# A change to a kernel

A Trainium2 kernel in raw Bass. Each change is traced through the code before it is run; then its result is given, and at the end why.

## The inputs

The reference program's inputs, by name, type and shape:

~~~text
x: float32 [16, 128, 512]
ctx_1024: float32 [16, 2048, 512]
L0_xattn_Wq: float32 [512, 512]
L0_xattn_bq: float32 [512]
L0_xattn_Wk: float32 [512, 32]
L0_xattn_bk: float32 [32]
L0_xattn_Wv: float32 [512, 32]
L0_xattn_bv: float32 [32]
L0_xattn_Wo: float32 [512, 512]
L0_xattn_bo: float32 [512]
L0_attn_Ww: float32 [512, 512]
L0_attn_Wr: float32 [512, 512]
L0_attn_decay: float32 [4]
L0_attn_log_alpha: float32 [4]
L0_ffn_Wg: float32 [512, 16]
L0_ffn_w1: float32 [16, 512, 2048]
L0_ffn_w2: float32 [16, 2048, 512]
~~~

## The kernel

This version passes the check below. Parts that the changes do not touch are left out, as marked.

~~~python
from contextlib import ExitStack
import numpy as np
import concourse.bass as bass
from concourse import mybir
F32, F32R, U32 = mybir.dt.float32, mybir.dt.float32r, mybir.dt.uint32
ALU, ACT, AX = mybir.AluOpType, mybir.ActivationFunctionType, mybir.AxisListType
P = 128
B, S, D = 16, 2048, 512
NH, HD = 16, 32
DC = D // P
KB = S // P
HG = NH // 4
DH = 4
CH = 64
E, F = 16, 2048
FT = F // P
CAP = (B * P + E - 1) // E
ROWS = E * CAP
EPS = 1e-5
SCALE = float(HD) ** -0.5
C_IDENT, C_UPPER, C_PAIR, C_PAIR_T, C_ONES, C_DUMP, C_LEVEL = range(7)
NCONST = C_LEVEL + 6
C_EXPO, C_EXPO_I = NCONST, NCONST + 1
NF, NHI, NL = 2, 4, 4
T0, TSTEP = 13.7, 2.25
MAX_AFTER, EXP_AFTER, LOW_AFTER = 0.4, 0.2, 0.6
LAG = 2.4
UNITS = HG * KB
class Lane:
    def __init__(self, sem):
        self.sem, self.per, self.n = sem, None, 0
class Stage:
    def __init__(self, name, lanes, events, clock=0.0):
        self.name, self.lanes, self.events, self.t, self.steps = name, lanes, events, clock, []
    def at(self, t):
        assert t >= self.t - 1e-9, (self.name, self.t, t)
        self.t = t
    def step(self, eng, fn, name=None, after=(), lane=None, by=1):
        if lane is None:
            lane = self.lanes[(self.name, eng)]
        if name is not None:
            lane.n += by
            assert name not in self.events, name
            self.events[name] = (lane, lane.n)
        self.steps.append((self.t, eng, fn, name is not None and (lane, by), tuple(after)))
    def stretch(self, end):
        self.steps = [(s[0] * end / self.t,) + s[1:] for s in self.steps]
    def dma(self, eng, fn, name, lane, after=()):
        self.step(eng, fn, name, after, lane, 16)
def issue(e, eng, parts, events, bases=None):
    merged = sorted(((s[0], n, j, s, b) for n, (st, b) in enumerate(parts)
                     for j, s in enumerate(st.steps)), key=lambda m: m[:3])
    for _, _, _, (_, on, fn, mark, after), b in merged:
        if on != eng:
            continue
        need = {}
        for a in after:
            name, ago = a if isinstance(a, tuple) else (a, 0)
            lane, k = events[name]
            if not isinstance(b, int) or b >= ago:
                off = b if isinstance(b, int) else b[1]
                need[lane] = max(need.get(lane, -10**6), (off - ago) * lane.per + k)
        for lane, n in need.items():
            if not isinstance(b, int):
                if lane not in bases:
                    bases[lane] = e.snap(b[0] * lane.per)
                n = bases[lane] + n
            e.wait_ge(lane.sem, n)
        ins = fn(e, b if isinstance(b, int) else b[0] + b[1])
        if mark:
            ins.then_inc(mark[0].sem, mark[1])
def first_pipeline(nc, T, keep):
    with ExitStack() as ctx:
        def sb(name, shape, dt=F32):
            return ctx.enter_context(nc.sbuf_tensor(name, shape, dt))
        def lane(name):
            return Lane(ctx.enter_context(nc.semaphore(name)))
        bank = [ctx.enter_context(nc.psum_tensor(f"bank{i}", [P, 512], F32)) for i in range(8)]
        A_BANK, B_BANK, PV_BANK, T_BANK, KV_BANK, POST = bank[0:2], bank[2:4], bank[4], bank[5], bank[6], bank[7]
        cst = sb("cst", [P, NCONST, P])
        ident = cst[:, C_IDENT, :]
        iota = sb("iota", [P, E])
        wq, wo, ww, wr = (sb(n, [P, DC, D]) for n in ("wq", "wo", "ww", "wr"))
        wkv2 = sb("wkv2", [P, DC, 4 * HD], F32R)
        wg = sb("wg", [P, DC, E])
        bq, bo, bkv = sb("bq", [P, D]), sb("bo", [P, D]), sb("bkv", [2 * HD, 1])
        decay, lalpha = sb("decay", [P, DH]), sb("lalpha", [P, DH])
        logg, alpha, gamma = sb("logg", [P, DH]), sb("alpha", [P, DH]), sb("gamma", [P, DH])
        decT, decI, dec1 = (sb(n, [P, DH, P]) for n in ("decT", "decI", "dec1"))
        mhalf, eps = sb("mhalf", [P, DH]), sb("eps", [P, 1])
        pad_dve, pad_pool = sb("pad_dve", [P, 1]), sb("pad_pool", [P, 1])
        cx = [sb(f"cx{c}", [P, 4, D]) for c in range(4)]
        cxh, cxl = sb("cxh", [P, DC, 512], F32R), sb("cxl", [P, DC, 512], F32R)
        kvlow, kvs = sb("kvlow", [2 * HD, 512]), sb("kvs", [P, 512])
        v3 = [sb(f"v3{i}", [P, KB, 2 * HD + 1], F32R) for i in range(2)]
# ... lines 96 to 107 left out
        mrow = [sb(f"mrow{i}", [4, P], F32R) for i in range(2)]
        rsum = sb("rsum", [P, 4])
        att = [sb(f"att{i}", [P, D]) for i in range(2)]
        xr, x1, xn2, x12, rk, V, Y, x2, xn3, turned = (
            sb(n, [P, D]) for n in ("xr", "x1", "xn2", "x12", "rk", "V", "Y", "x2", "xn3", "turned"))
        XT, MT, X, IT, Vn = xr, x1, xn2, rk, Y
        oT1 = xn2T = oT2 = xn3T = turned
        wkv = V[:, 0:2 * HD * DC].rearrange("p (c n) -> p c n", c=DC)
        expo = Y[:, 0:2 * P].rearrange("p (k t) -> p k t", k=2)
        rkT = sb("rkT", [P, DH, P + 1])
        st2, mv2, rs2 = sb("st2", [P, 6]), sb("mv2", [P, 2]), sb("rs2", [P, 2])
        st3, mv3, rs3 = sb("st3", [P, 6]), sb("mv3", [P, 2]), sb("rs3", [P, 2])
        ss, rn = sb("ss", [P, DH]), sb("rn", [P, DH])
        lg, eg, oh, oh2 = (sb(n, [P, E]) for n in ("lg", "eg", "oh", "oh2"))
        before = sb("before", [P, E])
        sc = sb("sc", [P, 12])
        sidx = sb("sidx", [P, 1], U32)
        gidx_all, gate_all = keep
        lanes = {(s, e): lane(f"{s}_{e}") for s in ("prep", "attn", "tail", "max", "post") for e in ("pe", "dve", "act", "pool")}
        L_ctx = [lane(f"ctx_in{c}") for c in range(4)]
        L_x, L_xr, L_x2, L_scat = lane("x_in"), lane("xr_in"), lane("x2_out"), lane("scatter_out")
        L_mrow = [lane(f"mrow_dma{g}") for g in range(HG)]
        ev = {}
        def aggregate(e, out, in_):
            e.memset(pad_dve[:], 0.0)
            return e.bn_aggr(out, in_)
        def scatter(e):
            e.tensor_tensor(pad_pool[:], mhalf[:, 0:1], mhalf[:, 0:1], ALU.mult)
            return e.indirect_dma_start(
                out=T["disp"][:], out_offset=bass.IndirectOffsetOnAxis(ap=sidx[:, 0:1], axis=0), in_=xn3[:],
                in_offset=None)
        def transposes(e, out, src, n=4, m=P):
            for j in range(n):
                i = e.transpose(out[0:m, j * P:(j + 1) * P], src(j), ident)
            return i
        def copy(on, e, out, in_):
            return e.copy(out, in_) if on == "act" else e.tensor_copy(out, in_)
        load = Stage("load", lanes, ev)
        for c in range(4):
            load.at(T0 + TSTEP * (4 * c + 3) + 0.5)
            load.dma("sp", lambda e, b, c=c: e.dma_start(cx[c][:], T["ctx"][bass.ds(b, 1)].rearrange(
                "o (p c k) d -> c p (o k) d", c=4, k=4)[c]), f"ctx{c}", L_ctx[c],
                after=[(f"T{4 * c + 3}", 1)])
        def prep_steps(st, q):
            st.at(0.0)
# ... lines 153 to 204 left out
            for k in range(KB):
# ... lines 206 to 221 left out
                if kk < 3:
                    continue
                def kv_proj(e, b, half):
                    for j in (2 * half, 2 * half + 1):
                        e.matmul(KV_BANK[:], wkv2[:, j, :], cxh[:, j, :], start=j == 0, stop=False)
                        i = e.matmul(KV_BANK[:], wkv2[:, j, :], cxl[:, j, :], start=False, stop=j == DC - 1)
                    return i
# ... lines 229 to 250 left out
        def maxima(st, g, q, t0, pace=0.7):
# ... lines 252 to 280 left out
        def attn_steps(st, tail, q):
# ... lines 282 to 294 left out
                        def free(by, n):
                            return f"{by}{u - n}" if u >= n else (f"{by}{u - n + UNITS}", 1)
# ... lines 297 to 301 left out
                    def low(st, g=g, k=k, u=u):
                        def free(by, n):
                            return f"{by}{u - n}" if u >= n else (f"{by}{u - n + UNITS}", 1)
                        st.step("pool", lambda e, b: e.tensor_tensor(
                            pl[u % NL][:], pf[u % NF][:], ph[u % NHI][:].bitcast(F32), ALU.subtract),
                            f"pl{u}", [f"exp{u}", free("PV", NL)])
                    mine.append((u + LOW_AFTER, low))
                    def weigh(st, g=g, k=k, u=u):
                        def f(e, b):
                            e.matmul(PV_BANK[0:2 * HD + 1, :], v3[q][:, k, :], ph[u % NHI][:], start=k == 0,
                                     stop=False)
                            return e.matmul(PV_BANK[0:2 * HD + 1, :], v3[q][:, k, :], pl[u % NL][:],
                                            start=False, stop=k == KB - 1)
# ... lines 315 to 319 left out
                def turn(st, g=g):
                    st.step("act", lambda e, b: e.copy(oS[:], PV_BANK[0:2 * HD + 1, :]), f"oS{g}",
                            [f"PV{g * KB + KB - 1}", f"oTp{g - 1}" if g else (f"oTp{HG - 1}", 1)])
                def turn2(st, g=g):
                    def f(e, b):
                        for j in range(4):
                            i = e.transpose(PV_BANK[:, 65 * j:65 * j + 65], oS[:, j * P:(j + 1) * P],
                                            ident[0:2 * HD + 1, 0:2 * HD + 1])
                        return i
                    st.step("pe", f, f"oTp{g}", [f"oS{g}"])
# ... lines 330 to 341 left out
            for t, f in sorted(mine, key=lambda m: m[0]):
                to = st if t < UNITS else tail
                to.at(t if t < UNITS else t - UNITS)
                f(to)
        def heads(ap, n=DH):
            return ap.rearrange("p (h t) -> p h t", h=n)
        def post_steps(st, q):
            hop = [3.0]
            def pe(fn, name, after=()):
                st.at(hop[0])
                st.step("pe", fn, name, list(after))
                hop[0] += 0.45
            def then(eng, fn, name, after=()):
                st.at(max(st.t, hop[0]))
                st.step(eng, fn, name, list(after))
            def gap(n=0.85):
                hop[0] = max(hop[0], st.t) + n
            def norm(src, dst, stt, mv, rs, tag, dep, war):
                then("dve", lambda e, b: e.bn_stats(stt[:], src[:]), "st" + tag, [dep])
                then("dve", lambda e, b: aggregate(e, mv[:], stt[:]), "mv" + tag, ["st" + tag])
                then("pool", lambda e, b: e.tensor_tensor(rs[:, 0:1], mv[:, 1:2], eps[:, 0:1], ALU.add), "ve" + tag,
                     ["mv" + tag])
                then("pool", lambda e, b: e.tensor_tensor(rs[:, 1:2], rs[:, 0:1], mhalf[:, 0:1], ALU.pow),
                     "rs" + tag, ["ve" + tag])
                gap(0.6)
                then("dve", lambda e, b: e.tensor_scalar(dst[:], src[:], mv[:, 0:1], rs[:, 1:2], ALU.subtract,
                                                         ALU.mult), "xn" + tag, ["mv" + tag, "rs" + tag] + war)
                gap(0.6)
            def project(name, lhs, w, after):
                for c in range(DC):
                    pe(lambda e, b, c=c: e.matmul(POST[:], lhs[:, c * P:(c + 1) * P], w[:, c, :], start=c == 0,
                                                  stop=c == DC - 1), name if c == DC - 1 else None,
                       after if c == 0 else [])
            def per_head(name, lhs, rhs, after):
                def f(e, b):
                    for h in range(DH):
                        i = e.matmul(POST[:, h * P:(h + 1) * P], lhs(h), rhs(h), start=True, stop=True)
                    return i
                pe(f, name, after)
            def cut(t):
                return lambda h: t[:, h * P:(h + 1) * P]
# ... lines 383 to 389 left out
            gap()
            project("x1p", oT1, wo, ["oT1"])
            then("dve", lambda e, b: e.tensor_tensor(x1[:], POST[:], xr[:], ALU.add), "x1", ["x1p", "xb"])
            norm(x1, xn2, st2, mv2, rs2, "2", "x1", [])
            then("pool", lambda e, b: e.tensor_tensor(x12[:], x1[:], xn2[:], ALU.add), "x12", ["xn2"])
            pe(lambda e, b: transposes(e, POST, cut(xn2)), "xn2Tp", ["xn2"])
            then("act", lambda e, b: e.copy(xn2T[:], POST[:]), "xn2T", ["xn2Tp"])
            then("dve", lambda e, b: e.tensor_tensor(rk[:], xn2[:], xn2[:], ALU.mult), "sq", ["xn2"])
# ... lines 398 to 449 left out
            then("act", lambda e, b: e.copy(oT2[:], POST[:]), "oT2", ["oT2p"])
            gap()
            project("x2p", oT2, wr, ["oT2"])
            then("dve", lambda e, b: e.tensor_tensor(x2[:], POST[:], x12[:], ALU.add), "x2",
                 ["x2p", "x12", ("x2out", 1)])
            st.dma("sp", lambda e, b: e.dma_start(T["x2"][bass.ds(b, 1)].rearrange("o p d -> p (o d)"), x2[:]),
                   "x2out", L_x2, after=["x2"])
            norm(x2, xn3, st3, mv3, rs3, "3", "x2", [("scat", 1)])
            pe(lambda e, b: transposes(e, POST, cut(xn3)), "xn3Tp", ["xn3"])
            then("act", lambda e, b: e.copy(xn3T[:], POST[:]), "xn3T", ["xn3Tp"])
            gap()
            def logits(e, b):
                for c in range(DC):
                    i = e.matmul(POST[:, 0:E], xn3T[:, c * P:(c + 1) * P], wg[:, c, :], start=c == 0,
                                 stop=c == DC - 1)
                return i
# ... lines 466 to 478 left out
            def places(e, b):
                e.matmul(POST[:, 0:E], cst[:, C_UPPER, :], oh[:], start=True, stop=False)
                return e.matmul(POST[:, 0:E], cst[:, C_ONES, :], before[:], start=False, stop=True)
# ... lines 482 to 495 left out
            then("dve", lambda e, b: e.scalar_tensor_tensor(sc[:, 10:11], sc[:, 9:10], sc[:, 5:6],
                                                            cst[:, C_DUMP, 0:1], ALU.mult, ALU.add), "d1",
                 ["d0", "valid"])
            then("dve", lambda e, b: e.tensor_copy(sidx[:], sc[:, 10:11]), "sidx", ["d1", ("scat", 1)])
            then("dve", lambda e, b: e.tensor_copy(gidx_all[:, bass.ds(b, 1)], sc[:, 8:9]), "gidx", ["row"])
            then("dve", lambda e, b: e.reciprocal(sc[:, 11:12], sc[:, 1:2]), "ginv", ["eg"])
            then("dve", lambda e, b: e.tensor_tensor(gate_all[:, bass.ds(b, 1)], sc[:, 11:12], sc[:, 5:6],
                                                     ALU.mult), "gate", ["ginv", "valid"])
            st.dma("pool", lambda e, b: scatter(e), "scat", L_scat, after=["sidx", "xn3"])
        pre, att_st, tail, post = {}, {}, {}, {}
        all_lanes = list(lanes.values()) + L_ctx + [L_x, L_xr, L_x2, L_scat] + L_mrow
        for q in (0, 1):
            names = ev if q == 0 else {}
# ... lines 509 to 525 left out
        def parts(i, known):
            out = []
            for off, sts in ((2, lambda q: [load]), (1, lambda q: [pre[q]]), (0, lambda q: att_st[q]),
                             (-1, lambda q: [tail[q], post[q]])):
                if known is not None:
                    b = known + off
                    if not 0 <= b < B:
                        continue
                    out += [(s, b) for s in sts(b % 2)]
                else:
                    reg, d = i
                    out += [(s, (reg, d + off)) for s in sts((d + off) % 2)]
            return out
        s_w, s_c, s_setup, s_zero = (ctx.enter_context(nc.semaphore(n)) for n in
                                     ("w_in", "const_in", "setup_dve", "zero_out"))
        s_sp = ctx.enter_context(nc.semaphore("setup_pool"))
        s_sa = ctx.enter_context(nc.semaphore("setup_act"))
        N_W, SETUP = 11, 2 + 3 * DH + 8
        def run(e, eng):
            for i in (-2, -1, 0, 1):
                issue(e, eng, parts(None, i), ev)
            with e.Fori(2, B - 3, 2) as r:
                bases = {}
                for d in (0, 1):
                    issue(e, eng, parts((r, d), None), ev, bases)
            for i in (B - 2, B - 1, B):
                issue(e, eng, parts(None, i), ev)
        block = ctx.enter_context(nc.Block())
        @block.sync
        def _(e):
            e.dma_start(cst[:], T["consts"][:, 0:NCONST, :]).then_inc(s_c, 16)
            e.dma_start(expo, T["consts"][:, C_EXPO:C_EXPO + 2, :]).then_inc(s_c, 16)
            for dst, src in ((iota[:], T["iota"]), (decay[:], T["decay"]), (lalpha[:], T["log_alpha"])):
                e.dma_start(dst, src).then_inc(s_c, 16)
            for dst, src in ((wq, "Wq"), (wkv[:, :, 0:HD], "Wk"), (wkv[:, :, HD:2 * HD], "Wv"), (wo, "Wo"),
                             (ww, "WwT"), (wr, "WrT"), (wg, "Wg")):
                e.dma_start(dst[:] if src not in ("Wk", "Wv") else dst,
                            T[src].rearrange("(c p) n -> p c n", p=P)).then_inc(s_w, 16)
            e.dma_start(bq[:], T["bq"]).then_inc(s_w, 16)
            e.dma_start(bo[:], T["bo"]).then_inc(s_w, 16)
            e.dma_start(bkv[0:HD, :], T["bk"]).then_inc(s_w, 16)
            e.dma_start(bkv[HD:2 * HD, :], T["bv"]).then_inc(s_w, 16)
            e.wait_ge(s_sp, 1)
            e.dma_start(T["disp"].rearrange("(n p) d -> p n d", p=P),
                        xn3[:].unsqueeze(1).to_broadcast([P, ROWS // P + 1, D])).then_inc(s_zero, 16)
            run(e, "sp")
            for l in all_lanes:
                if l.per:
                    e.wait_ge(l.sem, B * l.per)
        @block.gpsimd
        def _(e):
            e.memset(xn3[:], 0.0).then_inc(s_sp, 1)
            e.memset(mhalf[:], -0.5).then_inc(s_sp, 1)
            e.memset(eps[:], EPS).then_inc(s_sp, 1)
            e.memset(before[:], 0.0).then_inc(s_sp, 1)
            e.memset(rkT[:, :, 0:1], 0.0).then_inc(s_sp, 1)
            e.wait_ge(s_sp, 5)
            e.wait_ge(s_w, 16 * N_W)
            e.wait_ge(s_c, 80)
            e.wait_ge(s_zero, 16)
            e.wait_ge(s_setup, SETUP)
            run(e, "pool")
        @block.scalar
        def _(e):
            e.wait_ge(s_c, 80)
            e.activation(logg[:], decay[:], ACT.Exp, scale=-1.0).then_inc(s_sa, 1)
            e.activation(alpha[:], lalpha[:], ACT.Exp).then_inc(s_sa, 1)
            e.wait_ge(s_setup, 2)
            e.activation(logg[:], logg[:], ACT.Ln).then_inc(s_sa, 1)
            e.wait_ge(s_sa, 3)
            e.activation(gamma[:], logg[:], ACT.Exp).then_inc(s_sa, 1)
            for n, dst in enumerate((decT, decI)):
                for h in range(DH):
                    e.activation(dst[:, h, :], expo[:, n, :], ACT.Exp, scale=logg[:, h:h + 1]).then_inc(s_sa, 1)
            e.wait_ge(s_setup, SETUP)
            e.wait_ge(s_w, 16 * N_W)
            run(e, "act")
        @block.vector
        def _(e):
            n = [0]
            def own(ins):
                n[0] += 1
                ins.then_inc(s_setup, 1)
                e.wait_ge(s_setup, n[0])
            e.wait_ge(s_sa, 2)
            own(e.tensor_scalar(logg[:], logg[:], 1.0, None, ALU.add))
            own(e.reciprocal(logg[:], logg[:]))
            e.wait_ge(s_sa, 4 + 2 * DH)
            for h in range(DH):
                own(e.tensor_tensor(decT[:, h, :], decT[:, h, :], cst[:, C_UPPER, :], ALU.mult))
                own(e.scalar_tensor_tensor(decI[:, h, :], decI[:, h, :], alpha[:, h:h + 1], cst[:, C_UPPER, :],
                                           ALU.mult, ALU.mult))
            for h in range(DH):
                own(e.tensor_scalar(dec1[:, h, :], cst[:, C_PAIR, :], gamma[:, h:h + 1], None, ALU.mult))
            e.wait_ge(s_w, 16 * N_W)
            own(e.tensor_copy(wkv2[:, :, 0:2 * HD], wkv))
            own(e.tensor_tensor(wkv2[:, :, 2 * HD:4 * HD], wkv, wkv2[:, :, 0:2 * HD].bitcast(F32), ALU.subtract))
            for q in (0, 1):
                own(e.memset(v3[q][:, :, 2 * HD:2 * HD + 1].bitcast(F32), 1.0))
            own(e.memset(kvs[2 * HD:P, :], 0.0))
            for q in (0, 1):
                own(e.memset(kT[q][3 * HD:3 * HD + 1, :].bitcast(F32), 1.0))
            own(e.tensor_scalar(bq[:], bq[:], SCALE, None, ALU.mult))
            assert n[0] == SETUP
            e.wait_ge(s_sp, 5)
            run(e, "dve")
        @block.tensor
        def _(e):
            e.wait_ge(s_setup, SETUP)
            e.wait_ge(s_w, 16 * N_W)
            e.wait_ge(s_sp, 5)
            run(e, "pe")
def second_pipeline(nc, T):
    with ExitStack() as ctx:
        def sb(name, shape, dt=F32):
            return ctx.enter_context(nc.sbuf_tensor(name, shape, dt))
        def lane(name):
            return Lane(ctx.enter_context(nc.semaphore(name)))
        bank = [ctx.enter_context(nc.psum_tensor(f"ebank{i}", [P, 512], F32)) for i in range(8)]
        T_BANK, H_BANK, Y_BANK = bank[0], bank[1:5], bank[5:7]
        w1 = [sb(f"w1{i}", [P, DC, F]) for i in range(2)]
        w2 = [sb(f"w2{i}", [P, FT, D]) for i in range(2)]
        dis = [sb(f"dis{i}", [P, D]) for i in range(2)]
        dT = [sb(f"dT{i}", [P, DC, P]) for i in range(2)]
        hT = [sb(f"hT{i}", [P, 4 * P]) for i in range(4)]
        eo = [sb(f"eo{i}", [P, D]) for i in range(2)]
        ident = sb("eident", [P, P])
        lanes = {("expert", e): lane(f"expert_{e}") for e in ("pe", "dve", "act", "pool")}
        L_w1 = [[lane(f"w1_in{i}{j}") for j in range(2)] for i in range(2)]
        L_w2 = [[lane(f"w2_in{i}{j}") for j in range(2)] for i in range(2)]
        L_d, L_y = [lane(f"rows_in{i}") for i in range(2)], [lane(f"rows_out{i}") for i in range(2)]
        s_id = ctx.enter_context(nc.semaphore("ident_in"))
        ev, load, comp = {}, {}, {}
        for q in (0, 1):
            names = ev
            ld = Stage("load", lanes, names)
            cp = Stage("expert", lanes, names if q == 0 else {})
            if q:
                for l in lanes.values():
                    l.per, l.n = l.n, 0
            H = F // 2
            ld.at(0.0)
            ld.dma("sp", lambda e, b, q=q: e.dma_start(dis[q][:], T["disp"].rearrange("(n p) d -> n p d", p=P)[
                bass.ds(b, 1)].rearrange("o p d -> p (o d)")), f"rows{q}", L_d[q], after=[("dTp", 2)])
            for j in range(2):
                ld.at(1.0 + j)
                ld.dma("sp", lambda e, b, q=q, j=j: e.dma_start(
                    w1[q][:, :, j * H:(j + 1) * H], T["w1"][bass.ds(b, 1)].rearrange(
                        "o (c p) f -> p (o c) f", p=P)[:, :, j * H:(j + 1) * H]), f"w1{q}{j}", L_w1[q][j],
                    after=[(f"H{2 * j + 1}", 2)])
            for j in range(2):
                ld.at(3.0 + j)
# ... lines 678 to 681 left out
            def turn(e, b, q=q):
                for c in range(DC):
                    i = e.transpose(T_BANK[:, c * P:(c + 1) * P], dis[q][:, c * P:(c + 1) * P], ident[:])
                return i
# ... lines 686 to 696 left out
            def down(e, b, g, q):
                for f in range(4):
                    i = e.matmul(Y_BANK[q][:], hT[g][:, f * P:(f + 1) * P], w2[q][:, 4 * g + f, :],
                                 start=g == 0 and f == 0, stop=g == 3 and f == 3)
                return i
# ... lines 702 to 713 left out
                            [f"relu{g - 1}", f"w2{q}{(g - 1) // 2}"] + ([("eo", 2)] if g == 1 else []))
            cp.at(5.0)
            cp.step("pe", lambda e, b, q=q: down(e, b, 3, q), "Y3", ["relu3", f"w2{q}1"])
            cp.step("act", lambda e, b, q=q: e.copy(eo[q][:], Y_BANK[q][:]), "eo", ["Y3", (f"out{q}", 2)])
            cp.dma("sp", lambda e, b, q=q: e.dma_start(T["eo"].rearrange("(n p) d -> n p d", p=P)[
                bass.ds(b, 1)].rearrange("o p d -> p (o d)"), eo[q][:]), f"out{q}", L_y[q], after=["eo"])
            for n, v in cp.events.items():
                ev.setdefault(n, v)
            load[q], comp[q] = ld, cp
        for (_, l) in lanes.items():
# ... lines 724 to 730 left out
        def run(e, eng):
            def parts(r, i):
                b = [(load, i + 1), (comp, i)]
                if r is None:
                    return [(s[n % 2], n) for s, n in b if 0 <= n < E]
                return [(s[n % 2], (r, n)) for s, n in b]
            for i in (-1, 0, 1):
                issue(e, eng, parts(None, i), ev)
            with e.Fori(2, E - 3, 2) as r:
                bases = {}
                for d in (0, 1):
                    issue(e, eng, parts(r, d), ev, bases)
            for i in (E - 2, E - 1):
                issue(e, eng, parts(None, i), ev)
        block = ctx.enter_context(nc.Block())
        @block.sync
        def _(e):
            e.dma_start(ident[:], T["consts"][:, C_IDENT, :]).then_inc(s_id, 16)
            run(e, "sp")
            for l in list(lanes.values()) + halves:
                if l.per:
                    e.wait_ge(l.sem, E * l.per)
        @block.tensor
        def _(e):
            e.wait_ge(s_id, 16)
            run(e, "pe")
        @block.scalar
        def _(e):
            run(e, "act")
        @block.vector
        def _(e):
            run(e, "dve")
def last_part(nc, T, keep):
    N = 4
    with ExitStack() as ctx:
        gidx_all, gate_all = keep
        rows = [ctx.enter_context(nc.sbuf_tensor(f"rows{i}", [P, D], F32)) for i in range(N)]
        res = [ctx.enter_context(nc.sbuf_tensor(f"res{i}", [P, D], F32)) for i in range(N)]
        index = ctx.enter_context(nc.sbuf_tensor("index", [P, B], U32))
        s_rows, s_res, s_out = ([ctx.enter_context(nc.semaphore(f"{n}{i}")) for i in range(N)]
                                for n in ("s_rows", "s_res", "s_out"))
        s_sum, s_index = ctx.enter_context(nc.semaphore("s_sum")), ctx.enter_context(nc.semaphore("s_index"))
        block = ctx.enter_context(nc.Block())
        @block.gpsimd
        def _(e):
            e.wait_ge(s_index, 1)
            for b in range(B):
                if b >= N:
                    e.wait_ge(s_sum, b - N + 1)
                e.indirect_dma_start(out=rows[b % N][:], out_offset=None, in_=T["eo"][:],
                                     in_offset=bass.IndirectOffsetOnAxis(ap=index[:, b:b + 1], axis=0)
                                     ).then_inc(s_rows[b % N], 16)
        @block.sync
        def _(e):
            for b in range(B + N - 1):
                if b < B:
                    if b >= N:
                        e.wait_ge(s_out[b % N], 16 * (b // N))
                    e.dma_start(res[b % N][:], T["x2"][b]).then_inc(s_res[b % N], 16)
                if b >= N - 1:
                    o = b - N + 1
                    e.wait_ge(s_sum, o + 1)
                    e.dma_start(T["out"][o], res[o % N][:]).then_inc(s_out[o % N], 16)
            for i in range(N):
                e.wait_ge(s_out[i], 16 * (B // N))
        @block.vector
        def _(e):
            e.tensor_copy(index[:], gidx_all[:]).then_inc(s_index, 1)
            for b in range(B):
                e.wait_ge(s_rows[b % N], 16 * (b // N + 1))
                e.wait_ge(s_res[b % N], 16 * (b // N + 1))
                e.scalar_tensor_tensor(res[b % N][:], rows[b % N][:], gate_all[:, b:b + 1], res[b % N][:],
                                       ALU.mult, ALU.add).then_inc(s_sum, 1)
def program(nc, T):
    with ExitStack() as ctx:
        keep = [ctx.enter_context(nc.sbuf_tensor(n, [P, B], F32)) for n in ("gidx_all", "gate_all")]
        first_pipeline(nc, T, keep)
        nc.all_engine_barrier()
        second_pipeline(nc, T)
        nc.all_engine_barrier()
        last_part(nc, T, keep)
def tables():
    c = np.zeros((P, NCONST + 2, P), np.float32)
    r, q = np.arange(P)[:, None], np.arange(P)[None, :]
    c[:, C_IDENT] = r == q
    same = r // CH == q // CH
    c[:, C_EXPO] = np.where(r < q, np.where(same, q - r, CH - 1 - r), 0)
    c[:, C_EXPO_I] = np.where(r < q, np.where(same, q - r, q - 1 - r), 0)
    c[:, C_UPPER] = r < q
    c[:, C_PAIR] = -1.0 * ((r % 2 == 1) & (q == r - 1))
    c[:, C_PAIR_T] = -1.0 * ((q % 2 == 1) & (r == q - 1))
    c[:, C_ONES] = 1.0
    c[:, C_DUMP] = ROWS + r
    for n in range(6):
        s = 2 << n
        c[:, C_LEVEL + n] = (r // (2 * s) == q // (2 * s)) & (r % (2 * s) >= s) & (q % (2 * s) < s)
    return c
def kernel(**inputs):
# ... lines 829 to 831 left out
    g = {k: np.asarray(v) for k, v in inputs.items()}
    def rows(v):
        return np.ascontiguousarray(np.broadcast_to(v[None, :], (P, v.shape[0])))
    arrays = {
# ... lines 836 to 842 left out
    }
    T = {k: nc.dram_tensor(f"in_{k}", v.shape, F32, kind="ExternalInput").ap() for k, v in arrays.items()}
    T["out"] = nc.dram_tensor("out", (B, P, D), F32, kind="ExternalOutput").ap()
    T["x2"] = nc.dram_tensor("x2_scratch", (B, P, D), F32, kind="Internal").ap()
    T["disp"] = nc.dram_tensor("dispatched", (ROWS + P, D), F32, kind="Internal").ap()
    T["eo"] = nc.dram_tensor("expert_rows", (ROWS, D), F32, kind="Internal").ap()
    program(nc, T)
    r = run_bass_kernel_spmd(nc, [{f"in_{k}": v for k, v in arrays.items()}], core_ids=[0])
    return r.results[0]["out"]
~~~

## The check

Each version is built for the chip and then run in the instruction-level simulator with its race detector on. The run must end, and the outputs must be finite and agree with the reference within bounds. A version can fail by a data race, a semaphore race, a deadlock, NaN or inf, wrong values, a read of memory that it has not written, or a refusal by the build. The simulator fills memory that was never written with NaN and refuses most reads of bytes that still belong to an earlier tile.

## Change 1, to the kernel above

~~~diff
--- before.py
+++ after.py
@@ -18,6 +18,7 @@
 ROWS = E * CAP
 EPS = 1e-5
 SCALE = float(HD) ** -0.5
+ROUTE = 2 * D + 2
 C_IDENT, C_UPPER, C_PAIR, C_PAIR_T, C_ONES, C_DUMP, C_LEVEL = range(7)
 NCONST = C_LEVEL + 6
 C_EXPO, C_EXPO_I = NCONST, NCONST + 1
@@ -69,7 +70,11 @@
         ins = fn(e, b if isinstance(b, int) else b[0] + b[1])
         if mark:
             ins.then_inc(mark[0].sem, mark[1])
-def first_pipeline(nc, T, keep):
+def load_w1(e, T, dst, expert, half):
+    cols = slice(half * (F // 2), (half + 1) * (F // 2))
+    return e.dma_start(dst[:, :, cols], T["w1"][bass.ds(expert, 1)].rearrange(
+        "o (c p) f -> p (o c) f", p=P)[:, :, cols])
+def first_pipeline(nc, T, w1_first, w1_sems):
     with ExitStack() as ctx:
         def sb(name, shape, dt=F32):
             return ctx.enter_context(nc.sbuf_tensor(name, shape, dt))
@@ -89,7 +94,7 @@
         decT, decI, dec1 = (sb(n, [P, DH, P]) for n in ("decT", "decI", "dec1"))
         mhalf, eps = sb("mhalf", [P, DH]), sb("eps", [P, 1])
         pad_dve, pad_pool = sb("pad_dve", [P, 1]), sb("pad_pool", [P, 1])
-        cx = [sb(f"cx{c}", [P, 4, D]) for c in range(4)]
+        cx = [w1_first[:, c, :].rearrange("p (k d) -> p k d", k=4) for c in range(4)]
         cxh, cxl = sb("cxh", [P, DC, 512], F32R), sb("cxl", [P, DC, 512], F32R)
         kvlow, kvs = sb("kvlow", [2 * HD, 512]), sb("kvs", [P, 512])
         v3 = [sb(f"v3{i}", [P, KB, 2 * HD + 1], F32R) for i in range(2)]
@@ -108,8 +113,11 @@
         mrow = [sb(f"mrow{i}", [4, P], F32R) for i in range(2)]
         rsum = sb("rsum", [P, 4])
         att = [sb(f"att{i}", [P, D]) for i in range(2)]
-        xr, x1, xn2, x12, rk, V, Y, x2, xn3, turned = (
-            sb(n, [P, D]) for n in ("xr", "x1", "xn2", "x12", "rk", "V", "Y", "x2", "xn3", "turned"))
+        xr, x1, xn2, x12, rk, V, Y, turned = (
+            sb(n, [P, D]) for n in ("xr", "x1", "xn2", "x12", "rk", "V", "Y", "turned"))
+        route = sb("route", [P, ROUTE])
+        xn3, x2 = route[:, 0:D], route[:, D:2 * D]
+        token = sb("token", [P, 1])
         XT, MT, X, IT, Vn = xr, x1, xn2, rk, Y
         oT1 = xn2T = oT2 = xn3T = turned
         wkv = V[:, 0:2 * HD * DC].rearrange("p (c n) -> p c n", c=DC)
@@ -122,7 +130,6 @@
         before = sb("before", [P, E])
         sc = sb("sc", [P, 12])
         sidx = sb("sidx", [P, 1], U32)
-        gidx_all, gate_all = keep
         lanes = {(s, e): lane(f"{s}_{e}") for s in ("prep", "attn", "tail", "max", "post") for e in ("pe", "dve", "act", "pool")}
         L_ctx = [lane(f"ctx_in{c}") for c in range(4)]
         L_x, L_xr, L_x2, L_scat = lane("x_in"), lane("xr_in"), lane("x2_out"), lane("scatter_out")
@@ -134,7 +141,7 @@
         def scatter(e):
             e.tensor_tensor(pad_pool[:], mhalf[:, 0:1], mhalf[:, 0:1], ALU.mult)
             return e.indirect_dma_start(
-                out=T["disp"][:], out_offset=bass.IndirectOffsetOnAxis(ap=sidx[:, 0:1], axis=0), in_=xn3[:],
+                out=T["disp"][:], out_offset=bass.IndirectOffsetOnAxis(ap=sidx[:, 0:1], axis=0), in_=route[:],
                 in_offset=None)
         def transposes(e, out, src, n=4, m=P):
             for j in range(n):
@@ -145,7 +152,7 @@
         load = Stage("load", lanes, ev)
         for c in range(4):
             load.at(T0 + TSTEP * (4 * c + 3) + 0.5)
-            load.dma("sp", lambda e, b, c=c: e.dma_start(cx[c][:], T["ctx"][bass.ds(b, 1)].rearrange(
+            load.dma("sp", lambda e, b, c=c: e.dma_start(cx[c], T["ctx"][bass.ds(b, 1)].rearrange(
                 "o (p c k) d -> c p (o k) d", c=4, k=4)[c]), f"ctx{c}", L_ctx[c],
                 after=[(f"T{4 * c + 3}", 1)])
         def prep_steps(st, q):
@@ -357,14 +364,14 @@
             def gap(n=0.85):
                 hop[0] = max(hop[0], st.t) + n
             def norm(src, dst, stt, mv, rs, tag, dep, war):
-                then("dve", lambda e, b: e.bn_stats(stt[:], src[:]), "st" + tag, [dep])
+                then("dve", lambda e, b: e.bn_stats(stt[:], src), "st" + tag, [dep])
                 then("dve", lambda e, b: aggregate(e, mv[:], stt[:]), "mv" + tag, ["st" + tag])
                 then("pool", lambda e, b: e.tensor_tensor(rs[:, 0:1], mv[:, 1:2], eps[:, 0:1], ALU.add), "ve" + tag,
                      ["mv" + tag])
                 then("pool", lambda e, b: e.tensor_tensor(rs[:, 1:2], rs[:, 0:1], mhalf[:, 0:1], ALU.pow),
                      "rs" + tag, ["ve" + tag])
                 gap(0.6)
-                then("dve", lambda e, b: e.tensor_scalar(dst[:], src[:], mv[:, 0:1], rs[:, 1:2], ALU.subtract,
+                then("dve", lambda e, b: e.tensor_scalar(dst, src, mv[:, 0:1], rs[:, 1:2], ALU.subtract,
                                                          ALU.mult), "xn" + tag, ["mv" + tag, "rs" + tag] + war)
                 gap(0.6)
             def project(name, lhs, w, after):
@@ -390,7 +397,7 @@
             gap()
             project("x1p", oT1, wo, ["oT1"])
             then("dve", lambda e, b: e.tensor_tensor(x1[:], POST[:], xr[:], ALU.add), "x1", ["x1p", "xb"])
-            norm(x1, xn2, st2, mv2, rs2, "2", "x1", [])
+            norm(x1[:], xn2[:], st2, mv2, rs2, "2", "x1", [])
             then("pool", lambda e, b: e.tensor_tensor(x12[:], x1[:], xn2[:], ALU.add), "x12", ["xn2"])
             pe(lambda e, b: transposes(e, POST, cut(xn2)), "xn2Tp", ["xn2"])
             then("act", lambda e, b: e.copy(xn2T[:], POST[:]), "xn2T", ["xn2Tp"])
@@ -450,11 +457,11 @@
             then("act", lambda e, b: e.copy(oT2[:], POST[:]), "oT2", ["oT2p"])
             gap()
             project("x2p", oT2, wr, ["oT2"])
-            then("dve", lambda e, b: e.tensor_tensor(x2[:], POST[:], x12[:], ALU.add), "x2",
-                 ["x2p", "x12", ("x2out", 1)])
-            st.dma("sp", lambda e, b: e.dma_start(T["x2"][bass.ds(b, 1)].rearrange("o p d -> p (o d)"), x2[:]),
+            then("dve", lambda e, b: e.tensor_tensor(x2, POST[:], x12[:], ALU.add), "x2",
+                 ["x2p", "x12", ("x2out", 1), ("scat", 1)])
+            st.dma("sp", lambda e, b: e.dma_start(T["out"][bass.ds(b, 1)].rearrange("o p d -> p (o d)"), x2),
                    "x2out", L_x2, after=["x2"])
-            norm(x2, xn3, st3, mv3, rs3, "3", "x2", [("scat", 1)])
+            norm(x2, xn3, st3, mv3, rs3, "3", "x2", [])
             pe(lambda e, b: transposes(e, POST, cut(xn3)), "xn3Tp", ["xn3"])
             then("act", lambda e, b: e.copy(xn3T[:], POST[:]), "xn3T", ["xn3Tp"])
             gap()
@@ -497,11 +504,12 @@
                                                             cst[:, C_DUMP, 0:1], ALU.mult, ALU.add), "d1",
                  ["d0", "valid"])
             then("dve", lambda e, b: e.tensor_copy(sidx[:], sc[:, 10:11]), "sidx", ["d1", ("scat", 1)])
-            then("dve", lambda e, b: e.tensor_copy(gidx_all[:, bass.ds(b, 1)], sc[:, 8:9]), "gidx", ["row"])
-            then("dve", lambda e, b: e.reciprocal(sc[:, 11:12], sc[:, 1:2]), "ginv", ["eg"])
-            then("dve", lambda e, b: e.tensor_tensor(gate_all[:, bass.ds(b, 1)], sc[:, 11:12], sc[:, 5:6],
-                                                     ALU.mult), "gate", ["ginv", "valid"])
-            st.dma("pool", lambda e, b: scatter(e), "scat", L_scat, after=["sidx", "xn3"])
+            then("dve", lambda e, b: e.reciprocal(route[:, 2 * D:2 * D + 1], sc[:, 1:2]), "gate", ["eg"])
+            then("dve", lambda e, b: e.tensor_copy(route[:, 2 * D + 1:ROUTE].bitcast(U32), token[:]), "token",
+                 [("token1", 1)])
+            then("dve", lambda e, b: e.tensor_scalar(token[:], token[:], float(P), None, ALU.add), "token1",
+                 ["token"])
+            st.dma("pool", lambda e, b: scatter(e), "scat", L_scat, after=["sidx", "xn3", "gate", "token"])
         pre, att_st, tail, post = {}, {}, {}, {}
         all_lanes = list(lanes.values()) + L_ctx + [L_x, L_xr, L_x2, L_scat] + L_mrow
         for q in (0, 1):
@@ -538,11 +546,22 @@
             return out
         s_w, s_c, s_setup, s_zero = (ctx.enter_context(nc.semaphore(n)) for n in
                                      ("w_in", "const_in", "setup_dve", "zero_out"))
+        s_wq = ctx.enter_context(nc.semaphore("wq_in"))
         s_sp = ctx.enter_context(nc.semaphore("setup_pool"))
         s_sa = ctx.enter_context(nc.semaphore("setup_act"))
-        N_W, SETUP = 11, 2 + 3 * DH + 8
+        SETUP = 2 + 3 * DH + 9
         def run(e, eng):
             for i in (-2, -1, 0, 1):
+                if i == -1 and eng == "pe":
+                    e.wait_ge(s_wq, 16)
+                if i == 1 and eng in ("pe", "pool"):
+                    e.wait_ge(s_w, 16 * 5)
+                if i == 1 and eng in ("dve", "act", "pool"):
+                    e.wait_ge(s_zero, 16)
+                if i == 0 and eng == "act":
+                    e.wait_ge(s_sp, 2)
+                    e.dma_start(T["disp"].rearrange("(n p) d -> p n d", p=P),
+                                route[:].unsqueeze(1).to_broadcast([P, ROWS // P + 1, ROUTE])).then_inc(s_zero, 16)
                 issue(e, eng, parts(None, i), ev)
             with e.Fori(2, B - 3, 2) as r:
                 bases = {}
@@ -550,44 +569,46 @@
                     issue(e, eng, parts((r, d), None), ev, bases)
             for i in (B - 2, B - 1, B):
                 issue(e, eng, parts(None, i), ev)
+                if i == B - 2 and eng == "sp":
+                    lane, k = ev[f"T{KB - 1}"]
+                    e.wait_ge(lane.sem, (B - 1) * lane.per + k)
+                    for j in (0, 1):
+                        load_w1(e, T, w1_first, 0, j).then_inc(w1_sems[j], 16)
         block = ctx.enter_context(nc.Block())
+        def weight(e, dst, src, sem):
+            e.dma_start(dst, T[src].rearrange("(c p) n -> p c n", p=P)).then_inc(sem, 16)
         @block.sync
         def _(e):
+            weight(e, wkv[:, :, 0:HD], "Wk", s_c)
+            weight(e, wkv[:, :, HD:2 * HD], "Wv", s_c)
             e.dma_start(cst[:], T["consts"][:, 0:NCONST, :]).then_inc(s_c, 16)
             e.dma_start(expo, T["consts"][:, C_EXPO:C_EXPO + 2, :]).then_inc(s_c, 16)
-            for dst, src in ((iota[:], T["iota"]), (decay[:], T["decay"]), (lalpha[:], T["log_alpha"])):
-                e.dma_start(dst, src).then_inc(s_c, 16)
-            for dst, src in ((wq, "Wq"), (wkv[:, :, 0:HD], "Wk"), (wkv[:, :, HD:2 * HD], "Wv"), (wo, "Wo"),
-                             (ww, "WwT"), (wr, "WrT"), (wg, "Wg")):
-                e.dma_start(dst[:] if src not in ("Wk", "Wv") else dst,
-                            T[src].rearrange("(c p) n -> p c n", p=P)).then_inc(s_w, 16)
-            e.dma_start(bq[:], T["bq"]).then_inc(s_w, 16)
-            e.dma_start(bo[:], T["bo"]).then_inc(s_w, 16)
-            e.dma_start(bkv[0:HD, :], T["bk"]).then_inc(s_w, 16)
-            e.dma_start(bkv[HD:2 * HD, :], T["bv"]).then_inc(s_w, 16)
-            e.wait_ge(s_sp, 1)
-            e.dma_start(T["disp"].rearrange("(n p) d -> p n d", p=P),
-                        xn3[:].unsqueeze(1).to_broadcast([P, ROWS // P + 1, D])).then_inc(s_zero, 16)
+            for dst, src in ((iota[:], "iota"), (decay[:], "decay"), (lalpha[:], "log_alpha"), (bq[:], "bq"),
+                             (bkv[0:HD, :], "bk"), (bkv[HD:2 * HD, :], "bv")):
+                e.dma_start(dst, T[src]).then_inc(s_c, 16)
             run(e, "sp")
             for l in all_lanes:
                 if l.per:
                     e.wait_ge(l.sem, B * l.per)
         @block.gpsimd
         def _(e):
-            e.memset(xn3[:], 0.0).then_inc(s_sp, 1)
+            e.memset(route[:, 0:ROUTE - 1], 0.0).then_inc(s_sp, 1)
+            e.memset(route[:, ROUTE - 1:ROUTE], 1.0).then_inc(s_sp, 1)
             e.memset(mhalf[:], -0.5).then_inc(s_sp, 1)
             e.memset(eps[:], EPS).then_inc(s_sp, 1)
             e.memset(before[:], 0.0).then_inc(s_sp, 1)
             e.memset(rkT[:, :, 0:1], 0.0).then_inc(s_sp, 1)
-            e.wait_ge(s_sp, 5)
-            e.wait_ge(s_w, 16 * N_W)
-            e.wait_ge(s_c, 80)
-            e.wait_ge(s_zero, 16)
+            e.wait_ge(s_sp, 6)
+            e.wait_ge(s_c, 160)
             e.wait_ge(s_setup, SETUP)
             run(e, "pool")
         @block.scalar
         def _(e):
-            e.wait_ge(s_c, 80)
+            weight(e, wq[:], "Wq", s_wq)
+            for dst, src in ((wo, "Wo"), (ww, "WwT"), (wr, "WrT"), (wg, "Wg")):
+                weight(e, dst[:], src, s_w)
+            e.dma_start(bo[:], T["bo"]).then_inc(s_w, 16)
+            e.wait_ge(s_c, 160)
             e.activation(logg[:], decay[:], ACT.Exp, scale=-1.0).then_inc(s_sa, 1)
             e.activation(alpha[:], lalpha[:], ACT.Exp).then_inc(s_sa, 1)
             e.wait_ge(s_setup, 2)
@@ -598,7 +619,6 @@
                 for h in range(DH):
                     e.activation(dst[:, h, :], expo[:, n, :], ACT.Exp, scale=logg[:, h:h + 1]).then_inc(s_sa, 1)
             e.wait_ge(s_setup, SETUP)
-            e.wait_ge(s_w, 16 * N_W)
             run(e, "act")
         @block.vector
         def _(e):
@@ -617,7 +637,7 @@
                                            ALU.mult, ALU.mult))
             for h in range(DH):
                 own(e.tensor_scalar(dec1[:, h, :], cst[:, C_PAIR, :], gamma[:, h:h + 1], None, ALU.mult))
-            e.wait_ge(s_w, 16 * N_W)
+            own(e.tensor_scalar(token[:], cst[:, C_DUMP, 0:1], float(-ROWS), None, ALU.add))
             own(e.tensor_copy(wkv2[:, :, 0:2 * HD], wkv))
             own(e.tensor_tensor(wkv2[:, :, 2 * HD:4 * HD], wkv, wkv2[:, :, 0:2 * HD].bitcast(F32), ALU.subtract))
             for q in (0, 1):
@@ -627,15 +647,14 @@
                 own(e.memset(kT[q][3 * HD:3 * HD + 1, :].bitcast(F32), 1.0))
             own(e.tensor_scalar(bq[:], bq[:], SCALE, None, ALU.mult))
             assert n[0] == SETUP
-            e.wait_ge(s_sp, 5)
+            e.wait_ge(s_sp, 6)
             run(e, "dve")
         @block.tensor
         def _(e):
             e.wait_ge(s_setup, SETUP)
-            e.wait_ge(s_w, 16 * N_W)
-            e.wait_ge(s_sp, 5)
+            e.wait_ge(s_sp, 6)
             run(e, "pe")
-def second_pipeline(nc, T):
+def second_pipeline(nc, T, w1_first, w1_sems):
     with ExitStack() as ctx:
         def sb(name, shape, dt=F32):
             return ctx.enter_context(nc.sbuf_tensor(name, shape, dt))
@@ -643,17 +662,20 @@
             return Lane(ctx.enter_context(nc.semaphore(name)))
         bank = [ctx.enter_context(nc.psum_tensor(f"ebank{i}", [P, 512], F32)) for i in range(8)]
         T_BANK, H_BANK, Y_BANK = bank[0], bank[1:5], bank[5:7]
-        w1 = [sb(f"w1{i}", [P, DC, F]) for i in range(2)]
+        w1 = [w1_first, sb("w11", [P, DC, F])]
         w2 = [sb(f"w2{i}", [P, FT, D]) for i in range(2)]
-        dis = [sb(f"dis{i}", [P, D]) for i in range(2)]
+        dis = [sb(f"dis{i}", [P, ROUTE]) for i in range(2)]
+        index = [sb(f"index{i}", [P, 1], U32) for i in range(2)]
+        pad = sb("pad", [P, 1])
         dT = [sb(f"dT{i}", [P, DC, P]) for i in range(2)]
         hT = [sb(f"hT{i}", [P, 4 * P]) for i in range(4)]
         eo = [sb(f"eo{i}", [P, D]) for i in range(2)]
         ident = sb("eident", [P, P])
         lanes = {("expert", e): lane(f"expert_{e}") for e in ("pe", "dve", "act", "pool")}
-        L_w1 = [[lane(f"w1_in{i}{j}") for j in range(2)] for i in range(2)]
+        L_w1 = [[Lane(s) for s in w1_sems], [lane(f"w1_in1{j}") for j in range(2)]]
         L_w2 = [[lane(f"w2_in{i}{j}") for j in range(2)] for i in range(2)]
         L_d, L_y = [lane(f"rows_in{i}") for i in range(2)], [lane(f"rows_out{i}") for i in range(2)]
+        s_pad = ctx.enter_context(nc.semaphore("pad_set"))
         s_id = ctx.enter_context(nc.semaphore("ident_in"))
         ev, load, comp = {}, {}, {}
         for q in (0, 1):
@@ -663,15 +685,12 @@
             if q:
                 for l in lanes.values():
                     l.per, l.n = l.n, 0
-            H = F // 2
             ld.at(0.0)
             ld.dma("sp", lambda e, b, q=q: e.dma_start(dis[q][:], T["disp"].rearrange("(n p) d -> n p d", p=P)[
-                bass.ds(b, 1)].rearrange("o p d -> p (o d)")), f"rows{q}", L_d[q], after=[("dTp", 2)])
+                bass.ds(b, 1)].rearrange("o p d -> p (o d)")), f"rows{q}", L_d[q], after=[("eo", 2)])
             for j in range(2):
                 ld.at(1.0 + j)
-                ld.dma("sp", lambda e, b, q=q, j=j: e.dma_start(
-                    w1[q][:, :, j * H:(j + 1) * H], T["w1"][bass.ds(b, 1)].rearrange(
-                        "o (c p) f -> p (o c) f", p=P)[:, :, j * H:(j + 1) * H]), f"w1{q}{j}", L_w1[q][j],
+                ld.dma("sp", lambda e, b, q=q, j=j: load_w1(e, T, w1[q], b, j), f"w1{q}{j}", L_w1[q][j],
                     after=[(f"H{2 * j + 1}", 2)])
             for j in range(2):
                 ld.at(3.0 + j)
@@ -714,9 +733,18 @@
                             [f"relu{g - 1}", f"w2{q}{(g - 1) // 2}"] + ([("eo", 2)] if g == 1 else []))
             cp.at(5.0)
             cp.step("pe", lambda e, b, q=q: down(e, b, 3, q), "Y3", ["relu3", f"w2{q}1"])
-            cp.step("act", lambda e, b, q=q: e.copy(eo[q][:], Y_BANK[q][:]), "eo", ["Y3", (f"out{q}", 2)])
-            cp.dma("sp", lambda e, b, q=q: e.dma_start(T["eo"].rearrange("(n p) d -> n p d", p=P)[
-                bass.ds(b, 1)].rearrange("o p d -> p (o d)"), eo[q][:]), f"out{q}", L_y[q], after=["eo"])
+            cp.step("dve", lambda e, b, q=q: e.tensor_copy(index[q][:], dis[q][:, ROUTE - 1:ROUTE].bitcast(U32)),
+                    "index", [f"rows{q}", (f"out{q}", 2)])
+            cp.step("dve", lambda e, b, q=q: e.scalar_tensor_tensor(
+                eo[q][:], Y_BANK[q][:], dis[q][:, 2 * D:2 * D + 1], dis[q][:, D:2 * D], ALU.mult, ALU.add), "eo",
+                ["Y3", (f"out{q}", 2)])
+            def scatter(e, q=q):
+                e.tensor_tensor(pad[:], pad[:], pad[:], ALU.mult)
+                return e.indirect_dma_start(
+                    out=T["out"].rearrange("b p d -> (b p) d"),
+                    out_offset=bass.IndirectOffsetOnAxis(ap=index[q][:, 0:1], axis=0), in_=eo[q][:],
+                    in_offset=None, bounds_check=B * P - 1, oob_is_err=False)
+            cp.dma("pool", lambda e, b, f=scatter: f(e), f"out{q}", L_y[q], after=["eo", "index"])
             for n, v in cp.events.items():
                 ev.setdefault(n, v)
             load[q], comp[q] = ld, cp
@@ -734,7 +762,10 @@
                 if r is None:
                     return [(s[n % 2], n) for s, n in b if 0 <= n < E]
                 return [(s[n % 2], (r, n)) for s, n in b]
-            for i in (-1, 0, 1):
+            late = Stage("load", lanes, ev)
+            late.steps = [s for s in load[0].steps if s[3][0] not in L_w1[0]]
+            issue(e, eng, [(late, 0)], ev)
+            for i in (0, 1):
                 issue(e, eng, parts(None, i), ev)
             with e.Fori(2, E - 3, 2) as r:
                 bases = {}
@@ -754,61 +785,23 @@
         def _(e):
             e.wait_ge(s_id, 16)
             run(e, "pe")
+        @block.gpsimd
+        def _(e):
+            e.memset(pad[:], 0.0).then_inc(s_pad, 1)
+            e.wait_ge(s_pad, 1)
+            run(e, "pool")
         @block.scalar
         def _(e):
             run(e, "act")
         @block.vector
         def _(e):
             run(e, "dve")
-def last_part(nc, T, keep):
-    N = 4
-    with ExitStack() as ctx:
-        gidx_all, gate_all = keep
-        rows = [ctx.enter_context(nc.sbuf_tensor(f"rows{i}", [P, D], F32)) for i in range(N)]
-        res = [ctx.enter_context(nc.sbuf_tensor(f"res{i}", [P, D], F32)) for i in range(N)]
-        index = ctx.enter_context(nc.sbuf_tensor("index", [P, B], U32))
-        s_rows, s_res, s_out = ([ctx.enter_context(nc.semaphore(f"{n}{i}")) for i in range(N)]
-                                for n in ("s_rows", "s_res", "s_out"))
-        s_sum, s_index = ctx.enter_context(nc.semaphore("s_sum")), ctx.enter_context(nc.semaphore("s_index"))
-        block = ctx.enter_context(nc.Block())
-        @block.gpsimd
-        def _(e):
-            e.wait_ge(s_index, 1)
-            for b in range(B):
-                if b >= N:
-                    e.wait_ge(s_sum, b - N + 1)
-                e.indirect_dma_start(out=rows[b % N][:], out_offset=None, in_=T["eo"][:],
-                                     in_offset=bass.IndirectOffsetOnAxis(ap=index[:, b:b + 1], axis=0)
-                                     ).then_inc(s_rows[b % N], 16)
-        @block.sync
-        def _(e):
-            for b in range(B + N - 1):
-                if b < B:
-                    if b >= N:
-                        e.wait_ge(s_out[b % N], 16 * (b // N))
-                    e.dma_start(res[b % N][:], T["x2"][b]).then_inc(s_res[b % N], 16)
-                if b >= N - 1:
-                    o = b - N + 1
-                    e.wait_ge(s_sum, o + 1)
-                    e.dma_start(T["out"][o], res[o % N][:]).then_inc(s_out[o % N], 16)
-            for i in range(N):
-                e.wait_ge(s_out[i], 16 * (B // N))
-        @block.vector
-        def _(e):
-            e.tensor_copy(index[:], gidx_all[:]).then_inc(s_index, 1)
-            for b in range(B):
-                e.wait_ge(s_rows[b % N], 16 * (b // N + 1))
-                e.wait_ge(s_res[b % N], 16 * (b // N + 1))
-                e.scalar_tensor_tensor(res[b % N][:], rows[b % N][:], gate_all[:, b:b + 1], res[b % N][:],
-                                       ALU.mult, ALU.add).then_inc(s_sum, 1)
 def program(nc, T):
     with ExitStack() as ctx:
-        keep = [ctx.enter_context(nc.sbuf_tensor(n, [P, B], F32)) for n in ("gidx_all", "gate_all")]
-        first_pipeline(nc, T, keep)
-        nc.all_engine_barrier()
-        second_pipeline(nc, T)
-        nc.all_engine_barrier()
-        last_part(nc, T, keep)
+        w1_first = ctx.enter_context(nc.sbuf_tensor("w1_first", [P, DC, F], F32))
+        w1_sems = [ctx.enter_context(nc.semaphore(f"w1_in0{j}")) for j in range(2)]
+        first_pipeline(nc, T, w1_first, w1_sems)
+        second_pipeline(nc, T, w1_first, w1_sems)
 def tables():
     c = np.zeros((P, NCONST + 2, P), np.float32)
     r, q = np.arange(P)[:, None], np.arange(P)[None, :]
@@ -843,9 +836,7 @@
     }
     T = {k: nc.dram_tensor(f"in_{k}", v.shape, F32, kind="ExternalInput").ap() for k, v in arrays.items()}
     T["out"] = nc.dram_tensor("out", (B, P, D), F32, kind="ExternalOutput").ap()
-    T["x2"] = nc.dram_tensor("x2_scratch", (B, P, D), F32, kind="Internal").ap()
-    T["disp"] = nc.dram_tensor("dispatched", (ROWS + P, D), F32, kind="Internal").ap()
-    T["eo"] = nc.dram_tensor("expert_rows", (ROWS, D), F32, kind="Internal").ap()
+    T["disp"] = nc.dram_tensor("dispatched", (ROWS + P, ROUTE), F32, kind="Internal").ap()
     program(nc, T)
     r = run_bass_kernel_spmd(nc, [{f"in_{k}": v for k, v in arrays.items()}], core_ids=[0])
     return r.results[0]["out"]
~~~

### Trace

1. The diff in order.
 - `ROUTE = 1026`; a `load_w1` helper; `first_pipeline` takes `w1_first` and `w1_sems`.
 - `cx` becomes views of `w1_first`.
 - `xn3`, `x2`, gate and token share `route`; `token` is new; `gidx_all` and `gate_all` go.
 - `scatter` sends `route`. `norm` takes APs. `x2` gains `("scat", 1)`, and x2 goes to `T["out"]`.
 - Setup waits are split over `s_wq`, `s_w`, `s_c`, `s_zero`; SETUP grows by one.
 - `load_w1` for expert 0 is issued inside the first pipeline on sp.
 - Second pipeline: `dis` is 1026 wide, `eo` moves to dve, output is an indirect scatter on pool, and `pad` and `index` are new.
 - `last_part` and both `all_engine_barrier` calls are removed.

2. Setup counts. `s_c` receives Wk, Wv, cst, expo and six more, which is 10 × 16 = 160, the number waited. `s_w` receives wo, ww, wr, wg, bo, which is 80 = `16 * 5`. The `own` calls are 2 + 8 + 4, then token 1, wkv2 2, v3 2, kvs 1, kT 2, bq 1, so 23, and `2 + 3 * DH + 9` is 23. Pool memsets number 6, and the waits ask for 6. dve reads `wkv` and `bq` without waiting on `s_c` itself, but it waits `s_sa` ≥ 2, and act raises that only after `s_c` ≥ 160. The counts agree.

3. Weight users. `wo`, `wr` and `wg` are read on pe in post, first at i = 1, behind `e.wait_ge(s_w, 16 * 5)`. pe waits `s_wq` before i = -1, when prep 0 is issued. The reader of `bo` is on an unprinted line, so it is not judged.

4. Prefill of `disp`. act waits `s_sp` ≥ 2, and the first two increments are the two memsets covering route columns 0..1024 and 1025. The DMA broadcasts [128, 17, 1026] into 2176 rows, and ROWS + P = 2048 + 128 = 2176. Could dve overwrite `route` while it is read? Post 0 is issued at i = 1, and dve, act and pool wait `s_zero` ≥ 16 before it. The pool scatter to `disp` lies behind the same wait.

5. Reuse of `route` across batches. `scat` of batch b reads all 1026 columns. Batch b+1 writes x2 after `("scat", 1)`. The writes of xn3, gate and token carry no such wait; can one start early? All are dve steps of the same stage and come after x2 in its list, so the blocked x2 wait holds the queue in front of them. x2 also keeps `("x2out", 1)`. `scat` waits for sidx, xn3, gate and token, and x2 precedes xn3 by the norm chain.

6. Token values. `token` starts as C_DUMP − ROWS = p, then gains 128 per batch: b = 0 gives p, b = 1 gives 128 + p, b = 15 gives 1920 + p, at most 2047. `token` waits `("token1", 1)` and `token1` waits `token`, so both hazards on that buffer are covered. The copy converts fp32 to U32, exact at these sizes.

7. Unfilled slots. Column 1025 prefilled with 1.0 has bits 0x3F800000, or 1065353216 as U32. The U32 copy into `index` holds even through fp32, because that number is 127 × 2^23. It exceeds `B * P - 1` = 2047, and `oob_is_err=False` is given. Filled slots carry distinct tokens, so no row is named twice. Dropped tokens go to dump rows and keep x2 in `out`, the same as the former gate of zero.

8. Early `load_w1`. At i = B − 2 = 14, prep of batch 15 is issued, and load 16 is out of range. sp waits T15 at `15 * lane.per + k`, the last batch's transpose. The reload of `cx` was already guarded only by T{4c+3}, so T15 on in-order pe covers all four chunks. `late` drops exactly the steps whose lane is in `L_w1[0]`, so each semaphore gets its 16 once for expert 0. Expert 2's load waits `("H1", 2)` or `("H3", 2)`.

9. Second pipeline buffers. `dis[q]` is reloaded after `("eo", 2)`, and eo is now the last dve reader, with `index` before it on the same queue. `index[q]` and `eo[q]` wait `(f"out{q}", 2)`. Y_BANK[q] reuse waits `("eo", 2)` at g == 1. That line starts at g − 1 = 0, so it precedes the first `down`. eo's operands are one PSUM tensor, one SBUF tensor and an SBUF [P,1] scalar, legal for VectorE. Its `rows` wait is inherited from `index`.

10. `pad` on pool. `tensor_tensor(pad, pad, pad)` repeats per expert with no wait on the previous one. Is that a read-after-write hazard? The Trainium skill says consecutive Pool instructions are unsafe when one core reads partitions another core wrote. Here each partition reads itself, so the same Q7 core does both in order, and `s_pad` covers the memset. On hardware the value stays 0 and no later result reads it. A detector stricter than this would object, so some risk remains.

11. DRAM order. The rows DMA of the second pipeline is on sp after sp has waited every lane to `B * l.per`, including `L_scat` and `L_x2`. So `disp` is complete, and the x2 writes into `out` precede any pool scatter, which depends on rows through eo. Scatters of experts b and b+1 may be in flight together, as only `out{q}` two back is awaited. Their token rows are disjoint, so no bytes are shared; this holds if overlap is judged by actual rows.

12. Removed barriers. New SBUF tensors can take first-pipeline bytes, and engines such as pool begin with `memset(pad)`. What closes a `Block` is not printed. sp alone waits for all lanes explicitly, so this remains the largest open point, and a fault cannot be asserted from unseen builder behaviour.

13. Space. 32 KiB of `cx` moves into `w1_first`. In the second part the `dis` growth is about 4 KiB and w1 stays at two buffers. Growth is small beside the removed `keep` tensors and `last_part`.

14. Weighing. No printed line gives a definite failure. The riskiest new access is the expert scatter into `out` over rows x2out wrote; it is closed by sp's `e.wait_ge(l.sem, B * l.per)` ahead of the rows DMA. The remaining danger is a data race from the removed barriers, `pad`, or concurrent scatters. The forecast is a pass, with moderate confidence.

Verdict before the run: it passes the check (chance of passing: 60 in 100).

### Result

The version failed with a data race.

~~~text
RaceCondition: Single-core race (core 0)
READ(pad) without proper synchronization with prior op WRITE(pad) which is Pool instruction #1245, but this READ is only synchronized with Pool instructions through #1244.
Prior Instruction I-15681 :  PL TensorTensor wait:S[expert_dve]>=5 out=[dt.float32@pad_set:[[1, 128], [1, 1]]] in=[dt.float32@pad_set:[[1, 128], [1, 1]], dt.float32@pad_set:[[1, 128], [1, 1]]] op=AluOpType.mult 
Current Instruction I-15686 :  PL TensorTensor wait:S[expert_dve]>=10 out=[dt.float32@pad_set:[[1, 128], [1, 1]]] in=[dt.float32@pad_set:[[1, 128], [1, 1]], dt.float32@pad_set:[[1, 128], [1, 1]]] op=AluOpType.mult 
~~~

## Trying a fix

The message sets two Pool `TensorTensor` instructions on `pad` against each other. Prior I-15681 waits `expert_dve` >= 5, current I-15686 waits >= 10: one expert apart, with five counted dve steps each. The current one reads what the prior one, Pool instruction #1245, wrote, but is synchronized only through #1244. Change 1 set this off with `e.tensor_tensor(pad[:], pad[:], pad[:], ALU.mult)`: it is in place and raises no semaphore. `s_pad` covers only the memset, and `out{q}` is awaited two experts back. Step 10 met this read and let it pass by queue and core order, which the check does not accept. A repair must count each multiply's completion and make the next wait for it. Separate input and output would remove the read but leave successive writes unordered. The first pipeline's `scatter` reads `mhalf`, so it lacks this slip.

~~~diff
--- before.py
+++ after.py
@@ -739,11 +739,12 @@
                 eo[q][:], Y_BANK[q][:], dis[q][:, 2 * D:2 * D + 1], dis[q][:, D:2 * D], ALU.mult, ALU.add), "eo",
                 ["Y3", (f"out{q}", 2)])
+            cp.step("pool", lambda e, b: e.tensor_tensor(pad[:], pad[:], pad[:], ALU.mult), "pad",
+                    ["eo", "index", ("pad", 1)])
             def scatter(e, q=q):
-                e.tensor_tensor(pad[:], pad[:], pad[:], ALU.mult)
                 return e.indirect_dma_start(
                     out=T["out"].rearrange("b p d -> (b p) d"),
                     out_offset=bass.IndirectOffsetOnAxis(ap=index[q][:, 0:1], axis=0), in_=eo[q][:],
                     in_offset=None, bounds_check=B * P - 1, oob_is_err=False)
-            cp.dma("pool", lambda e, b, f=scatter: f(e), f"out{q}", L_y[q], after=["eo", "index"])
+            cp.dma("pool", lambda e, b, f=scatter: f(e), f"out{q}", L_y[q])
             for n, v in cp.events.items():
                 ev.setdefault(n, v)
~~~

Each multiply now raises `expert_pool` by one, and expert b waits for b increments, so both its read and its write follow the previous write. The scatter stays behind the multiply's waits for `eo` and `index` on the same queue. The lane's `per` becomes 1, giving 16 at sp's final wait. No space is added. The main risk is a fault hidden so far: scatters of neighbouring experts into `out` may be judged by the whole tensor. A pass is somewhat more likely than not. Chance of passing: 66 in 100.

The patched version passed the check.

The run confirms that counting each multiply and making the next wait for it satisfies the check; the patched version was not run on a chip. It cures the fault, and gives up only the freedom to start a multiply before the previous one completes. Dropping `after` from the DMA was not tested alone. The waits for 5 and 10 bear out "five counted dve steps each", though not all five steps are printed. "A repair must count each multiply's completion" is too strict: an input column that the multiply never writes would also end the reported read. Whether the check would then accept the uncounted successive writes was not run.

## Why change 1 failed

The deciding rule is the message's: a Pool read of bytes that an earlier Pool instruction wrote needs a wait or an explicit drain covering that write, queue order notwithstanding. Before the change no such multiply existed in the second pipeline, and the first pipeline's wrote `pad_pool`, which no printed line reads.

A chip would not be harmed: the memset is waited for, 0 × 0 is 0, and each core reads its own rows. The added wait meets the check's rule and changes no output there.

The trace in hindsight. Step 10 reached the right line and then went wrong. It asked about the read-after-write, answered it with "the same Q7 core does both in order", and left the checker's answer as "some risk remains". That argument concerns silicon; whether the race detector credits queue order was assumed, not tested.

The printed code hinted that it does not. `e.wait_ge(s_pad, 1)` guards Pool's own memset, `"rs" + tag` waits for `"ve" + tag` on Pool, and `own` makes VectorE wait after each setup instruction.

Step 14 then named `pad` among the dangers but still forecast a pass. Its "No printed line gives a definite failure" is false: the in-place multiply on `pad` is such a line. The other two dangers, the removed barriers and the concurrent scatters, are unchanged in the patched version, which passed. The counts in steps 2, 4 and 7 hold on recount, and so do the sizes in step 13. The comparison that ends step 13 does not: the two removed `keep` tensors are 128 bytes a partition together, and `last_part` allocated its tiles only after `second_pipeline` had returned, so neither offsets the 4 KiB growth of `dis`; space was not what failed.

To carry over. When an instruction is added, a padding one included, check whether it reads bytes that an earlier instruction on the same engine wrote, its own previous repetition included, and whether a wait or an explicit drain that covers that write stands before the read. Answer separately for the race detector and for the chip.
